# A change to a kernel

A Trainium2 kernel in Tile for eight cores. Each change is traced through the code before it is run; then its result is given, and at the end why.

## The inputs

From the reference program:

~~~python
kernel_name = 'mk_xattn_ffn_d1_seqx_r4_490dae'
~~~

The reference program's inputs, by name, type and shape, before any split over the cores:

~~~text
x: bfloat16 [2, 1024, 256]
ctx_1024: bfloat16 [2, 77, 256]
L0_xattn_W_attn: bfloat16 [256, 768]
L0_xattn_b_attn: bfloat16 [768]
L0_xattn_W_proj: bfloat16 [256, 256]
L0_xattn_b_proj: bfloat16 [256]
L0_ffn_W_fc: bfloat16 [1024, 256]
L0_ffn_ln_w: bfloat16 [1024]
L0_ffn_ln_b: bfloat16 [1024]
L0_ffn_W_proj: bfloat16 [256, 1024]
~~~

## The kernel

This version passes the check below.

~~~python
from contextlib import ExitStack
from concourse import bass, mybir
BF = mybir.dt.bfloat16
F32 = mybir.dt.float32
I32 = mybir.dt.int32
AL = mybir.AluOpType
AF = mybir.ActivationFunctionType
AX = mybir.AxisListType
EXT = 80
NK = 9
NEG = -1e30
UNITS = [[[0, 1], [2, 3, 4]], [[0, 1], [2, 3], [4, 5], [6, 7, 8]]]
def input_shard_spec():
    return {"x": ("core_a", None, None), "ctx_1024": ("core_a", None, None)}
def kernel(tc, ins, outs):
    nc = tc.nc
    with ExitStack() as es:
        Kern(tc, nc, ins, outs[0], es).run()
class Kern:
    def __init__(self, tc, nc, ins, out, es):
        self.tc, self.nc, self.ins, self.out = tc, nc, ins, out
        self.cp = es.enter_context(tc.sbuf_pool(name="const", bufs=1))
        self.wk = es.enter_context(tc.sbuf_pool(name="work", bufs=3))
        self.pp = es.enter_context(tc.sbuf_pool(name="pt", bufs=4))
        self.ps_s = es.enter_context(tc.psum_pool(name="ps_s", bufs=2))
        self.ps_a = es.enter_context(tc.psum_pool(name="ps_a", bufs=1))
        self.ps_m = es.enter_context(tc.psum_pool(name="ps_m", bufs=3))
    def ct(self, shape, dt, name):
        return self.cp.tile(shape, dt, name=name)
    def pm(self):
        return self.ps_m.tile([128, 512], F32, name="pm")
    def loads(self):
        nc, ins, ct = self.nc, self.ins, self.ct
        x, ctx, b_attn = ins["x"], ins["ctx_1024"], ins["L0_xattn_b_attn"]
        w_proj = ins["L0_xattn_W_proj"]
        self.xt = ct([128, 8, 256], BF, "xt")
        xv = x[0].rearrange("(t p) d -> p t d", p=128)
        def xl(eng, t2):
            eng.dma_start(out=self.xt[:, 2 * t2:2 * t2 + 2, :], in_=xv[:, 2 * t2:2 * t2 + 2, :])
        self.wa = ct([128, 2, 768], BF, "wa")
        self.brow = ct([4, 128], BF, "brow")
        self.ctxs = ct([77, 256], BF, "ctxs")
        self.bv = ct([128, 256], BF, "bv")
        self.wTf = ct([128, 2, 1024], BF, "wTf")
        self.wTo = ct([128, 8, 256], BF, "wTo")
        self.wp = ct([128, 4, 256], BF, "wp")
        self.lnr = ct([16, 128], BF, "lnr")
        xl(nc.sync, 0)
        nc.scalar.dma_start(out=self.brow[:], in_=b_attn[0:512].rearrange("(t p) -> t p", p=128))
        xl(nc.sync, 1)
        nc.scalar.dma_start(out=self.ctxs[:], in_=ctx[0])
        nc.sync.dma_start(out=self.wa[:], in_=ins["L0_xattn_W_attn"].rearrange("(k p) c -> p k c", p=128))
        xl(nc.scalar, 2)
        nc.sync.dma_start(out=self.bv[:], in_=b_attn[512:768].rearrange("(o c) -> o c", o=1).broadcast_to([128, 256]))
        xl(nc.scalar, 3)
        nc.sync.dma_start_transpose(out=self.wTf[:], in_=ins["L0_ffn_W_fc"][:, :])
        nc.sync.dma_start_transpose(out=self.wTo[:], in_=ins["L0_ffn_W_proj"][:, :])
        nc.sync.dma_start(out=self.lnr[0:8, :], in_=ins["L0_ffn_ln_w"].rearrange("(t p) -> t p", p=128))
        nc.sync.dma_start(out=self.lnr[8:16, :], in_=ins["L0_ffn_ln_b"].rearrange("(t p) -> t p", p=128))
        nc.vector.memset(self.wp[:].rearrange("p a b -> p (a b)").bitcast(F32), 0.0)
        wpv = w_proj.rearrange("(g h r) d -> h r g d", g=4, h=4, r=16)
        for h in range(4):
            nc.sync.dma_start(out=self.wp[32 * h:32 * h + 16, :, :], in_=wpv[h])
        nc.sync.dma_start(out=self.wp[16:17, 0, :], in_=ins["L0_xattn_b_proj"].rearrange("(o c) -> o c", o=1))
    def consts(self):
        nc, ct = self.nc, self.ct
        IS = self.IS = ct([128, 160], BF, "IS")
        self.ident = IS[:, 0:128]
        nc.gpsimd.memset(IS[:, 0:128], 1.0)
        nc.gpsimd.affine_select(out=IS[:, 0:128], in_=IS[:, 0:128], pattern=[[1, 128]], compare_op=AL.is_equal, fill=0.0, base=0, channel_multiplier=-1)
        pidx = ct([128, 1], I32, "pidx")
        nc.gpsimd.iota(pidx[:], pattern=[[0, 1]], base=0, channel_multiplier=1)
        xi = ct([128, 211], F32, "xi")
        nc.gpsimd.iota(xi[:], pattern=[[1, 211]], base=-84, channel_multiplier=0, allow_small_or_imprecise_dtypes=True)
        ii = ct([128, 2, 32], F32, "ii")
        nc.gpsimd.iota(ii[:], pattern=[[0, 2], [1, 32]], base=0, channel_multiplier=0, allow_small_or_imprecise_dtypes=True)
        self.mhalf = ct([128, 2], F32, "mhalf")
        nc.gpsimd.memset(self.mhalf[:], -0.5)
        j = self.j = nc.gpsimd.partition_id() % 4
        nc.gpsimd.tensor_copy(out=IS[:, 128:160], in_=IS[:, 0:128].rearrange("p (g u) -> p g u", u=4)[:, :, bass.ds(j, 1)])
        V = self.V = ct([128, NK, 16, 32], BF, "V")
        Vi = V[:].rearrange("p k h c -> p (k h c)").bitcast(I32)
        nc.vector.memset(Vi[:, 0:1280], 0x3F803F80)
        self.xnT = ct([128, 2, 1152], BF, "xnT")
        self.KT = ct([128, 2, 1152], BF, "KT")
        nc.vector.memset(self.xnT[:, :, 0:EXT], 0.0)
        nc.vector.memset(self.xnT[:, :, 1104:1152], 0.0)
        nc.vector.memset(self.KT[:, :, 64:EXT], 0.0)
        nc.vector.memset(self.KT[:, :, 1104:1152], 0.0)
        nc.vector.memset(self.KT[:, :, 592:640], 0.0)
        nc.vector.memset(self.xnT[:, :, 592:640], 0.0)
        nc.vector.memset(Vi[:, 1280:2304], 0x3F803F80)
        c32i = ct([128, 2], I32, "c32i")
        nc.vector.tensor_single_scalar(c32i[:, 0:1], pidx[:], 31, op=AL.bitwise_and)
        nc.vector.tensor_scalar(out=c32i[:, 1:2], in0=pidx[:], scalar1=4, scalar2=1, op0=AL.logical_shift_right, op1=AL.bitwise_and)
        cf = ct([128, 4], F32, "cf")
        nc.vector.tensor_scalar(out=cf[:, 0:1], in0=c32i[:, 0:1], scalar1=4.0, scalar2=None, op0=AL.mult)
        nc.vector.tensor_copy(out=cf[:, 1:2], in_=c32i[:, 0:1])
        nc.vector.tensor_copy(out=cf[:, 3:4], in_=c32i[:, 1:2])
        nc.vector.tensor_scalar(out=cf[:, 2:3], in0=cf[:, 3:4], scalar1=-1.0, scalar2=1.0, op0=AL.mult, op1=AL.add)
        self.pmk = ct([128, 2, 128], BF, "pmk")
        nc.vector.tensor_copy(out=self.pmk[:], in_=cf[:, 2:4].unsqueeze(2).broadcast_to([128, 2, 128]))
        lx = ct([128, 211], F32, "lx")
        nc.vector.tensor_scalar(out=lx[:], in0=xi[:], scalar1=cf[:, 0:1], scalar2=None, op0=AL.subtract)
        la = ct([128, 211], F32, "la")
        nc.vector.tensor_single_scalar(la[:], lx[:], 0.0, op=AL.is_ge)
        self.lext = ct([128, 211], BF, "lext")
        nc.vector.scalar_tensor_tensor(out=self.lext[:], in0=lx[:], scalar=3.0, in1=la[:], op0=AL.is_le, op1=AL.mult)
        self.R = ct([128, 2, 32], BF, "R")
        nc.vector.tensor_scalar(out=self.R[:], in0=ii[:], scalar1=cf[:, 1:2], scalar2=NEG, op0=AL.is_le, op1=AL.mult)
        self.ones = ct([128, 32], BF, "ones")
        nc.vector.memset(self.ones[:], 1.0)
        self.LL = ct([128, 208], BF, "LL")
        self.rowm = ct([128, 2], F32, "rowm")
    def consts2(self):
        nc, ct = self.nc, self.ct
        nc.gpsimd.tensor_copy(out=self.LL[:], in_=self.lext[:, bass.ds(3 - self.j, 208)])
        rowm = self.rowm
        nc.gpsimd.memset(rowm[:], 1.0)
        nc.gpsimd.affine_select(out=rowm[:, 0:1], in_=rowm[:, 0:1], pattern=[[0, 1]], compare_op=AL.is_ge, fill=0.0, base=-80, channel_multiplier=1)
        nc.gpsimd.affine_select(out=rowm[:, 1:2], in_=rowm[:, 1:2], pattern=[[0, 1]], compare_op=AL.is_ge, fill=0.0, base=76, channel_multiplier=-1)
        onec0 = ct([128, 1], F32, "onec0")
        nc.gpsimd.tensor_tensor(out=onec0[:], in0=rowm[:, 0:1], in1=rowm[:, 1:2], op=AL.add)
        nc.gpsimd.tensor_copy(out=self.V[:, 0, :, 16:32], in_=onec0[:].unsqueeze(1).broadcast_to([128, 16, 16]))
    def ln_stats(self, tp):
        nc = self.nc
        st = self.wk.tile([128, 2, 6], F32, name="st")
        mv = self.wk.tile([128, 2, 2], F32, name="mv")
        for q in range(2):
            nc.vector.bn_stats(out=st[:, q, :], in_=self.xt[:, 2 * tp + q, :])
        for q in range(2):
            nc.vector.bn_aggr(out=mv[:, q, :], in_=st[:, q, :])
        ve = self.wk.tile([128, 2], F32, name="ve")
        nc.vector.tensor_scalar_add(ve[:], mv[:, :, 1], 1e-5)
        rs = self.wk.tile([128, 2], F32, name="rs")
        nc.gpsimd.tensor_tensor(out=rs[:], in0=ve[:], in1=self.mhalf[:], op=AL.pow)
        self.lnd[tp] = (mv, rs)
    def ln_apply(self, tp):
        nc = self.nc
        mv, rs = self.lnd[tp]
        for q in range(2):
            t = 2 * tp + q
            xn = self.wk.tile([128, 256], BF, name="xn")
            nc.vector.tensor_scalar(out=xn[:], in0=self.xt[:, t, :], scalar1=mv[:, q, 0:1], scalar2=rs[:, q:q + 1], op0=AL.subtract, op1=AL.mult)
            pt = self.pm()
            for hf in range(2):
                nc.tensor.matmul(pt[:, 160 * hf:160 * hf + 160], lhsT=xn[:, 128 * hf:128 * hf + 128], rhs=self.IS[:], start=True, stop=True)
            ptv = pt[:, 0:320].rearrange("p (h c) -> p h c", h=2)
            nc.scalar.copy(out=self.xnT[:, :, EXT + 128 * t:EXT + 128 * t + 128], in_=ptv[:, :, 0:128])
            nc.scalar.copy(out=self.xqT[:, :, 32 * t:32 * t + 32], in_=ptv[:, :, 128:160])
    def k_proj(self, n, hf, eng="act"):
        nc = self.nc
        pk = self.pm()
        for kd in range(2):
            nc.tensor.matmul(pk[:], lhsT=self.wa[:, kd, 256 + 128 * hf:384 + 128 * hf], rhs=self.xnT[:, kd, EXT + 512 * n:EXT + 512 * n + 512], start=(kd == 0), stop=(kd == 1))
        o = self.KT[:, hf, EXT + 512 * n:EXT + 512 * n + 512]
        if eng == "act":
            nc.scalar.activation(out=o, in_=pk[:], func=AF.Identity, bias=self.bcol[:, 2 + hf:3 + hf])
        else:
            nc.vector.tensor_scalar(out=o, in0=pk[:], scalar1=self.bcol[:, 2 + hf:3 + hf], scalar2=None, op0=AL.add)
    def q_proj(self, n):
        nc = self.nc
        pq = self.pm()
        for hf in range(2):
            for kd in range(2):
                nc.tensor.matmul(pq[:, 128 * hf:128 * hf + 128], lhsT=self.wa[:, kd, 128 * hf:128 * hf + 128], rhs=self.xqT[:, kd, 128 * n:128 * n + 128], start=(kd == 0), stop=(kd == 1))
        for hf in range(2):
            nc.vector.scalar_tensor_tensor(out=self.QT[:, hf, :, 128 * n:128 * n + 128], in0=pq[:, 128 * hf:128 * hf + 128].unsqueeze(1).broadcast_to([128, 2, 128]),
                                           scalar=self.bcol[:, hf:hf + 1], in1=self.pmk[:], op0=AL.add, op1=AL.mult)
    def v_proj(self, ks):
        nc = self.nc
        pv = self.pm()
        for q, k in enumerate(ks):
            o = pv[:, 256 * q:256 * q + 256]
            for kd in range(2):
                nc.tensor.matmul(o, lhsT=self.xnT[:, kd, 128 * k:128 * k + 128], rhs=self.wa[:, kd, 512:768], start=(kd == 0), stop=(kd == 1 and k != 0))
            if k == 0:
                nc.tensor.matmul(o, lhsT=self.IS[0:77, 0:128], rhs=self.ctxs[:], start=False, stop=True)
            bvt = self.bv
            if k == 0:
                bvt = self.ct([128, 256], BF, "bv0")
                nc.vector.tensor_scalar(out=bvt[:], in0=self.bv[:], scalar1=self.rowm[:, 0:1], scalar2=None, op0=AL.mult)
            nc.vector.tensor_tensor(out=self.V[:, k, :, 0:16], in0=o.rearrange("p (h c) -> p h c", h=16), in1=bvt[:].rearrange("p (h c) -> p h c", h=16), op=AL.add)
    def kwin(self, s, k):
        lo, hi = 128 * s, 128 * s + 128
        i0 = 0 if k == 0 else 32 * k - 20
        return max(lo, i0), hi, i0
    def s_unit(self, s, g, ui):
        nc = self.nc
        u = UNITS[s][ui]
        hf = g // 2
        wins = [self.kwin(s, k) for k in u]
        offs, o = [], 0
        for a, b, _ in wins:
            offs.append(o)
            o += 2 * (b - a)
        sps = self.ps_s.tile([128, 2, 512], F32, name="sps")
        for q, k in enumerate(u):
            a, b, i0 = wins[q]
            n = b - a
            ml, mh = max(a, i0), min(b, i0 + 32)
            for pi in range(2):
                r = (2 * g + pi) % 4
                rs_ = slice(32 * r, 32 * r + 32)
                ov = sps[:, pi, offs[q]:offs[q] + 2 * n].rearrange("p (h c) -> p h c", h=2)
                nc.tensor.matmul(ov, lhsT=self.KT[rs_, hf, 128 * k:128 * k + 128], rhs=self.QT[rs_, hf, :, a:b], start=(q == 0), stop=False, skip_group_check=True)
            if mh > ml:
                for pi in range(2):
                    r = (2 * g + pi) % 4
                    rs_ = slice(32 * r, 32 * r + 32)
                    ov = sps[:, pi, offs[q]:offs[q] + 2 * n].rearrange("p (h c) -> p h c", h=2)
                    LLs = self.LL[rs_, 0:128] if k == 0 else self.LL[rs_, 80:208]
                    nc.tensor.matmul(ov[:, :, ml - a:mh - a], lhsT=LLs, rhs=self.R[rs_, :, ml - i0:mh - i0], start=False, stop=False, skip_group_check=True)
        self.su[(s, g, ui)] = (sps, wins, offs, o)
    def exp_unit(self, s, g, ui):
        sps, wins, offs, o = self.su[(s, g, ui)]
        P = self.pp.tile([128, 2, 512], BF, name="P")
        self.nc.scalar.activation(out=P[:, :, 0:o], in_=sps[:, :, 0:o], func=AF.Exp, scale=0.25)
        self.pu[(s, g, ui)] = P
    def pv_unit(self, s, g, ui):
        nc = self.nc
        _, wins, offs, o = self.su[(s, g, ui)]
        P = self.pu[(s, g, ui)]
        u = UNITS[s][ui]
        kl = NK if s else 5
        for q, k in enumerate(u):
            a, b, i0 = wins[q]
            n = b - a
            for h in range(4):
                pi, par = h // 2, h % 2
                pv = P[:, pi, offs[q] + par * n:offs[q] + par * n + n]
                nc.tensor.matmul(self.acc[32 * h:32 * h + 32, g, a - 128 * s:b - 128 * s], lhsT=self.V[:, k, 4 * g + h, :], rhs=pv, start=(k == 0), stop=(k == kl - 1), skip_group_check=True, tile_position=(0, 32 * h))
    def norm(self, s, g):
        nc = self.nc
        rec = self.wk.tile([128, 128], F32, name="rec")
        nc.vector.reciprocal(out=rec[:], in_=self.acc[:, g, :])
        rec2 = self.wk.tile([128, 128], F32, name="rec2")
        nc.vector.stream_shuffle(out=rec2[:], in_=rec[:], mask=[16] * 32)
        nc.vector.tensor_tensor(out=self.yT[:, s, g, :], in0=self.acc[:, g, :], in1=rec2[:], op=AL.mult)
    def wq_gamma(self, w, wid):
        nc = self.nc
        wf = w[:].rearrange("p a b -> p (a b)")
        ab = self.ct([128, 2048], BF, "wabs%d" % wid)
        nc.vector.tensor_single_scalar(ab[:].bitcast(I32), wf.bitcast(I32), 0x7FFF7FFF, op=AL.bitwise_and)
        pg = self.pm()
        for c in range(4):
            nc.tensor.matmul(pg[32 * c:32 * c + 32, :], lhsT=self.ones[:], rhs=ab[:, 512 * c:512 * c + 512], start=True, stop=True, tile_position=(0, 32 * c))
        gs = self.ct([128, 1], F32, "gs%d" % wid)
        nc.vector.tensor_reduce(out=gs[:], in_=pg[:], axis=AX.X, op=AL.add)
        return gs
    def wq_thr(self, gs, wid):
        nc = self.nc
        p2 = self.pm()
        nc.tensor.matmul(p2[:, 0:1], lhsT=self.q32[:], rhs=gs[:], start=True, stop=True)
        th = self.ct([128, 2], F32, "th%d" % wid)
        nc.vector.tensor_scalar(out=th[:, 0:1], in0=p2[:, 0:1], scalar1=1.0 / (1024 * 256), scalar2=1e-6, op0=AL.mult, op1=AL.add)
        nc.vector.tensor_single_scalar(th[:, 1:2], th[:, 0:1], -0.5, op=AL.mult)
        nc.vector.tensor_single_scalar(th[:, 0:1], th[:, 0:1], 0.5, op=AL.mult)
        return th
    def wq_tern(self, w, th, wid, out):
        nc = self.nc
        wf = w[:].rearrange("p a b -> p (a b)")
        qa = self.ct([128, 2048], BF, "qa%d" % wid)
        qb = self.ct([128, 2048], BF, "qb%d" % wid)
        nc.vector.tensor_scalar(out=qa[:], in0=wf, scalar1=th[:, 0:1], scalar2=None, op0=AL.is_gt)
        nc.vector.tensor_scalar(out=qb[:], in0=wf, scalar1=th[:, 1:2], scalar2=None, op0=AL.is_lt)
        nc.gpsimd.tensor_tensor(out=out[:].rearrange("p a b -> p (a b)"), in0=qa[:], in1=qb[:], op=AL.subtract)
    def wconst(self):
        nc, ct = self.nc, self.ct
        self.q32 = ct([128, 128], F32, "q32")
        nc.gpsimd.memset(self.q32[:], 1.0 / 32.0)
    def lnw_cols(self):
        nc = self.nc
        pl = self.pm()
        nc.tensor.matmul(pl[:, 0:16], lhsT=self.lnr[:], rhs=self.IS[0:16, 0:16], start=True, stop=True)
        self.lwb = self.ct([128, 16], F32, "lwb")
        nc.vector.tensor_copy(out=self.lwb[:], in_=pl[:, 0:16])
        self.lbr = self.ct([128, 8, 32], BF, "lbr")
        nc.vector.tensor_copy(out=self.lbr[:], in_=self.lwb[:, 8:16].unsqueeze(2).broadcast_to([128, 8, 32]))
    def wpr_scale(self):
        nc = self.nc
        for ht in range(8):
            nc.vector.tensor_scalar(out=self.wpr[:, ht, 0:256], in0=self.wqT[:, ht, :], scalar1=self.lwb[:, ht:ht + 1], scalar2=None, op0=AL.mult)
    def wcol(self):
        nc = self.nc
        pc = self.pm()
        for r in range(2):
            for c in range(4):
                ht = 4 * r + c
                nc.tensor.matmul(pc[32 * c:32 * c + 32, 0:256], lhsT=self.ones[:], rhs=self.wpr[:, ht, 0:256], start=(r == 0), stop=(r == 1), tile_position=(0, 32 * c), skip_group_check=True)
        pb = self.pm()
        for r in range(2):
            for c in range(4):
                ht = 4 * r + c
                nc.tensor.matmul(pb[32 * c:32 * c + 32, 0:256], lhsT=self.lbr[:, ht, :], rhs=self.wqT[:, ht, :], start=(r == 0), stop=(r == 1), tile_position=(0, 32 * c), skip_group_check=True)
        cs = self.ct([128, 512], F32, "cs")
        nc.vector.tensor_copy(out=cs[:, 0:256], in_=pc[:, 0:256])
        nc.vector.tensor_copy(out=cs[:, 256:512], in_=pb[:, 0:256])
        self.cs = cs
    def wcol2(self):
        nc = self.nc
        p2 = self.pm()
        nc.tensor.matmul(p2[:], lhsT=self.q32[:], rhs=self.cs[:], start=True, stop=True)
        self.cneg = self.ct([128, 256], F32, "cneg")
        nc.vector.tensor_scalar(out=self.cneg[:], in0=p2[:, 0:256], scalar1=-1.0, scalar2=None, op0=AL.mult)
        self.bW = self.ct([128, 256], F32, "bW")
        nc.vector.tensor_copy(out=self.bW[:], in_=p2[:, 256:512])
    def post_a(self, s):
        nc = self.nc
        px = self.pm()
        self.px = getattr(self, "px", {})
        self.px[s] = px
        nc.tensor.matmul(px[:, 0:256], lhsT=self.ident, rhs=self.xown[:, s, :], start=True, stop=False, skip_group_check=True)
        for g in range(4):
            nc.tensor.matmul(px[:, 0:256], lhsT=self.yT[:, s, g, :], rhs=self.wp[:, g, :], start=False, stop=(g == 3), skip_group_check=True)
        st = self.wk.tile([128, 6], F32, name="st1")
        nc.vector.bn_stats(out=st[:], in_=px[:, 0:256])
        mv = self.wk.tile([128, 2], F32, name="mv1")
        nc.vector.bn_aggr(out=mv[:], in_=st[:])
        ve = self.wk.tile([128, 1], F32, name="ve1")
        nc.vector.tensor_scalar_add(ve[:], mv[:, 1:2], 1e-5)
        rs = self.wk.tile([128, 1], F32, name="rs1")
        nc.gpsimd.tensor_tensor(out=rs[:], in0=ve[:], in1=self.mhalf[:, 0:1], op=AL.pow)
        self.pa[s] = (mv, rs)
    def post_b(self, s, act):
        nc = self.nc
        px = self.px[s]
        mv, rs = self.pa[s]
        xn = self.wk.tile([128, 256], BF, name="xn1")
        nc.vector.tensor_scalar(out=xn[:], in0=px[:, 0:256], scalar1=mv[:, 0:1], scalar2=rs[:], op0=AL.subtract, op1=AL.mult)
        pt = px
        for hf in range(2):
            nc.tensor.matmul(pt[:, 256 + 128 * hf:384 + 128 * hf], lhsT=xn[:, 128 * hf:128 * hf + 128], rhs=self.ident, start=True, stop=True, skip_group_check=True)
        x2T = self.wk.tile([128, 2, 128], BF, name="x2T")
        (nc.scalar.copy if act else nc.vector.tensor_copy)(out=x2T[:, 0, :], in_=pt[:, 256:384])
        nc.vector.tensor_copy(out=x2T[:, 1, :], in_=pt[:, 384:512])
        xb = self.ct([128, 256], F32, "xb%d" % s)
        nc.vector.tensor_tensor(out=xb[:], in0=px[:, 0:256], in1=self.bW[:], op=AL.add)
        self.pb_[s] = (x2T, xb)
    def post_c(self, s):
        nc = self.nc
        x2T, xb = self.pb_[s]
        ph = [self.pm(), self.pm()]
        for hb in range(2):
            for q in range(4):
                ht = hb * 4 + q
                for kd in range(2):
                    nc.tensor.matmul(ph[hb][:, 128 * q:128 * q + 128], lhsT=self.wqf[:, kd, 128 * ht:128 * ht + 128], rhs=x2T[:, kd, :], start=(kd == 0), stop=(kd == 1))
        self.ph[s] = ph
    def post_d(self, s):
        nc = self.nc
        gT = self.ct([128, 8, 128], BF, "gT%d" % s)
        for hb in range(2):
            nc.scalar.activation(out=gT[:, 4 * hb:4 * hb + 4, :], in_=self.ph[s][hb][:].rearrange("p (a b) -> p a b", a=4), func=AF.Gelu)
        self.gT[s] = gT
    def post_e(self, s, dst):
        nc = self.nc
        gT = self.gT[s]
        x2T, xb = self.pb_[s]
        pp = self.ps_s.tile([128, 2, 512], F32, name="sps")
        po, pg = pp[:, 0, :], pp[:, 1, :]
        for ht in range(8):
            nc.tensor.matmul(po[:, 0:257], lhsT=gT[:, ht, :], rhs=self.wpr[:, ht, 0:257], start=(ht == 0), stop=(ht == 7))
            nc.tensor.matmul(pg[:, 0:128], lhsT=gT[:, ht, :], rhs=gT[:, ht, :], start=(ht == 0), stop=(ht == 7))
        mu = self.wk.tile([128, 4], F32, name="mu")
        junk = self.wk.tile([128, 128], F32, name="junk")
        nc.vector.tensor_scalar(out=mu[:, 0:1], in0=po[:, 256:257], scalar1=1.0 / 1024, scalar2=None, op0=AL.mult)
        nc.vector.tensor_tensor(out=mu[:, 2:3], in0=mu[:, 0:1], in1=mu[:, 0:1], op=AL.mult)
        nc.vector.scalar_tensor_tensor(out=junk[:], in0=pg[:, 0:128], scalar=1.0 / 1024, in1=self.ident, op0=AL.mult, op1=AL.mult, accum_out=mu[:, 1:2])
        nc.vector.tensor_scalar(out=mu[:, 3:4], in0=mu[:, 1:2], scalar1=mu[:, 2:3], scalar2=1e-5, op0=AL.subtract, op1=AL.add)
        rs2 = self.wk.tile([128, 1], F32, name="rs2")
        nc.gpsimd.tensor_tensor(out=rs2[:], in0=mu[:, 3:4], in1=self.mhalf[:, 0:1], op=AL.pow)
        t1 = self.wk.tile([128, 256], F32, name="t1")
        nc.vector.scalar_tensor_tensor(out=t1[:], in0=self.cneg[:], scalar=mu[:, 0:1], in1=po[:, 0:256], op0=AL.mult, op1=AL.add)
        nc.vector.scalar_tensor_tensor(out=dst, in0=t1[:], scalar=rs2[:], in1=xb[:], op0=AL.mult, op1=AL.add)
    def run(self):
        tc, nc, ct = self.tc, self.nc, self.ct
        self.lnd, self.su, self.pu = {}, {}, {}
        self.pa, self.pb_, self.ph, self.gT = {}, {}, {}, {}
        outt = [ct([128, 256], BF, "outt%d" % s) for s in range(2)]
        recv = [ct([128, 8, 256], BF, "recv%d" % s) for s in range(2)]
        self.yT = ct([128, 2, 4, 128], BF, "yT")
        self.xqT = ct([128, 2, 256], BF, "xqT")
        self.QT = ct([128, 2, 2, 256], BF, "QT")
        self.bcol = ct([128, 4], F32, "bcol")
        self.wqf = ct([128, 2, 1024], BF, "wqf")
        self.wqT = ct([128, 8, 256], BF, "wqT")
        self.wpr = ct([128, 8, 258], BF, "wpr")
        self.acc = self.ps_a.tile([128, 4, 128], F32, name="acc")
        self.xown = ct([128, 2, 256], BF, "xown")
        x = self.ins["x"]
        with tc.manual_schedule():
            self.loads()
            self.consts()
            self.ln_stats(0)
            self.ln_stats(1)
            pb = self.pm()
            nc.tensor.matmul(pb[:, 0:4], lhsT=self.brow[:], rhs=self.IS[0:4, 0:4], start=True, stop=True)
            nc.scalar.copy(out=self.bcol[:], in_=pb[:, 0:4])
            pc = self.pm()
            for hf in range(2):
                nc.tensor.matmul(pc[:, 77 * hf:77 * hf + 77], lhsT=self.ctxs[:, 128 * hf:128 * hf + 128], rhs=self.IS[0:77, 0:77], start=True, stop=True)
            nc.scalar.copy(out=self.KT[:, :, 0:77], in_=pc[:, 0:154].rearrange("p (h c) -> p h c", h=2))
            self.ln_apply(0)
            self.ln_stats(2)
            self.ln_apply(1)
            self.consts2()
            self.ln_stats(3)
            self.k_proj(0, 0)
            self.q_proj(0)
            self.s_unit(0, 0, 0)
            self.exp_unit(0, 0, 0)
            self.v_proj([0, 1])
            self.s_unit(0, 0, 1)
            self.exp_unit(0, 0, 1)
            self.v_proj([2, 3])
            self.pv_unit(0, 0, 0)
            self.k_proj(0, 1, "dve")
            self.v_proj([4])
            nc.gpsimd.dma_start(out=self.xown[:], in_=x[0].rearrange("(s p u) d -> p s u d", s=2, u=4)[:, :, bass.ds(self.j, 1), :])
            self.wconst()
            units = [(0, g, u) for g in range(4) for u in range(2)] + [(1, g, u) for g in range(4) for u in range(4)]
            fill = {}
            def at(i, f, *a):
                fill.setdefault(i, []).append((f, a))
            at(0, self.ln_apply, 2)
            at(1, self.ln_apply, 3)
            at(2, self.q_proj, 1)
            at(2, self.k_proj, 1, 0)
            at(3, self.v_proj, [5, 6])
            at(4, self.v_proj, [7, 8])
            at(5, self.k_proj, 1, 1, "dve")
            at(7, self.v_proj, [4])
            st = {}
            at(7, lambda: st.update(g0=self.wq_gamma(self.wTo, 0)))
            at(8, lambda: st.update(t0=self.wq_thr(st["g0"], 0)))
            at(8, self.lnw_cols)
            at(9, lambda: self.wq_tern(self.wTo, st["t0"], 0, self.wqT))
            at(10, lambda: st.update(g1=self.wq_gamma(self.wTf, 1)))
            at(11, lambda: st.update(t1=self.wq_thr(st["g1"], 1)))
            at(11, lambda: self.wq_tern(self.wTf, st["t1"], 1, self.wqf))
            at(12, self.wpr_scale)
            at(13, self.wcol)
            at(14, self.wcol2)
            at(14, lambda: nc.gpsimd.memset(self.wpr[:, :, 256:258], 1.0))
            at(16, self.post_a, 0)
            at(18, self.post_b, 0, False)
            at(20, self.post_c, 0)
            n = len(units)
            for i in range(n):
                if i + 2 < n:
                    self.s_unit(*units[i + 2])
                    self.exp_unit(*units[i + 2])
                if i > 0:
                    self.pv_unit(*units[i])
                s, g, u = units[i]
                if u == len(UNITS[s]) - 1:
                    self.norm(s, g)
                for f, a in fill.get(i, []):
                    f(*a)
            outv = self.out.rearrange("b (s p u) d -> s b p u d", s=2, u=4)
            def store(s):
                for b in range(2):
                    eng = nc.sync if b == 0 else nc.scalar
                    eng.dma_start(out=outv[s, b], in_=recv[s][:, 4 * b:4 * b + 4, :])
            self.post_a(1)
            self.post_d(0)
            self.post_b(1, True)
            self.post_e(0, outt[0][:])
            with tc.collective(replica_groups=[list(range(8))], shared_outs=[recv[0][:], recv[1][:]], sems=2) as cc:
                i0 = cc.remote_dma_broadcast_einops(recv[0][:], outt[0][:], remote_sem=cc.sems[0], repeat="R p f -> S p R f")
                self.post_c(1)
                self.post_d(1)
                self.post_e(1, outt[1][:])
                i1 = cc.remote_dma_broadcast_einops(recv[1][:], outt[1][:], remote_sem=cc.sems[1], repeat="R p f -> S p R f")
                cc.wait_inc(cc.sems[0], i0, acquire=[recv[0][:]])
                store(0)
                cc.wait_inc(cc.sems[1], i1, acquire=[recv[1][:]])
                store(1)
~~~

## The check

Each version is built for the chip and then run in the instruction-level simulator with its race detector on. The run must end, and the outputs must be finite and agree with the reference within bounds. A version can fail by a data race, a semaphore race, a deadlock, NaN or inf, wrong values, a read of memory that it has not written, or a refusal by the build. The simulator fills memory that was never written with NaN and refuses most reads of bytes that still belong to an earlier tile. Tile gives a tile its slot at its first write; tiles of one tag take their slots in the order in which the code first writes them, while other ready work may be reordered; a deadlock over slots is found when the kernel is built.

## Change 1, to the kernel above

~~~diff
--- before.py
+++ after.py
@@ -23,8 +23,8 @@
         self.wk = es.enter_context(tc.sbuf_pool(name="work", bufs=3))
         self.pp = es.enter_context(tc.sbuf_pool(name="pt", bufs=4))
         self.ps_s = es.enter_context(tc.psum_pool(name="ps_s", bufs=2))
-        self.ps_a = es.enter_context(tc.psum_pool(name="ps_a", bufs=1))
-        self.ps_m = es.enter_context(tc.psum_pool(name="ps_m", bufs=3))
+        self.ps_a = es.enter_context(tc.psum_pool(name="ps_a", bufs=2))
+        self.ps_m = es.enter_context(tc.psum_pool(name="ps_m", bufs=2))
     def ct(self, shape, dt, name):
         return self.cp.tile(shape, dt, name=name)
     def pm(self):
@@ -40,19 +40,23 @@
         self.wa = ct([128, 2, 768], BF, "wa")
         self.brow = ct([4, 128], BF, "brow")
         self.ctxs = ct([77, 256], BF, "ctxs")
-        self.bv = ct([128, 256], BF, "bv")
+        self.bvv = ct([128, 3, 256], BF, "bvv")
         self.wTf = ct([128, 2, 1024], BF, "wTf")
         self.wTo = ct([128, 8, 256], BF, "wTo")
         self.wp = ct([128, 4, 256], BF, "wp")
         self.lnr = ct([16, 128], BF, "lnr")
+        self.ones_f = ct([1, 2], F32, "ones_f")
+        nc.vector.memset(self.ones_f[:], 0.0)
         xl(nc.sync, 0)
         nc.scalar.dma_start(out=self.brow[:], in_=b_attn[0:512].rearrange("(t p) -> t p", p=128))
         xl(nc.sync, 1)
         nc.scalar.dma_start(out=self.ctxs[:], in_=ctx[0])
         nc.sync.dma_start(out=self.wa[:], in_=ins["L0_xattn_W_attn"].rearrange("(k p) c -> p k c", p=128))
         xl(nc.scalar, 2)
-        nc.sync.dma_start(out=self.bv[:], in_=b_attn[512:768].rearrange("(o c) -> o c", o=1).broadcast_to([128, 256]))
+        nc.sync.dma_start(out=self.bvv[:], in_=b_attn[512:768].rearrange("(o q c) -> o q c", o=1, q=1).broadcast_to([128, 3, 256]))
         xl(nc.scalar, 3)
+        dmy = ct([1, 2], F32, "dmy")
+        nc.scalar.activation(out=dmy[:], in_=self.ones_f[:], func=AF.Exp)
         nc.sync.dma_start_transpose(out=self.wTf[:], in_=ins["L0_ffn_W_fc"][:, :])
         nc.sync.dma_start_transpose(out=self.wTo[:], in_=ins["L0_ffn_W_proj"][:, :])
         nc.sync.dma_start(out=self.lnr[0:8, :], in_=ins["L0_ffn_ln_w"].rearrange("(t p) -> t p", p=128))
@@ -66,21 +70,27 @@
         nc, ct = self.nc, self.ct
         IS = self.IS = ct([128, 160], BF, "IS")
         self.ident = IS[:, 0:128]
+        V = self.V = ct([128, NK, 16, 32], BF, "V")
+        self.Vi = V[:].rearrange("p k h c -> p (k h c)").bitcast(I32)
+        pidx = ct([128, 1], I32, "pidx")
+        nc.gpsimd.iota(pidx[:], pattern=[[0, 1]], base=0, channel_multiplier=1)
         nc.gpsimd.memset(IS[:, 0:128], 1.0)
         nc.gpsimd.affine_select(out=IS[:, 0:128], in_=IS[:, 0:128], pattern=[[1, 128]], compare_op=AL.is_equal, fill=0.0, base=0, channel_multiplier=-1)
-        pidx = ct([128, 1], I32, "pidx")
-        nc.gpsimd.iota(pidx[:], pattern=[[0, 1]], base=0, channel_multiplier=1)
         xi = ct([128, 211], F32, "xi")
         nc.gpsimd.iota(xi[:], pattern=[[1, 211]], base=-84, channel_multiplier=0, allow_small_or_imprecise_dtypes=True)
         ii = ct([128, 2, 32], F32, "ii")
         nc.gpsimd.iota(ii[:], pattern=[[0, 2], [1, 32]], base=0, channel_multiplier=0, allow_small_or_imprecise_dtypes=True)
         self.mhalf = ct([128, 2], F32, "mhalf")
         nc.gpsimd.memset(self.mhalf[:], -0.5)
+        rowm = self.rowm = ct([128, 2], F32, "rowm")
+        nc.gpsimd.memset(rowm[:], 1.0)
+        nc.gpsimd.affine_select(out=rowm[:, 0:1], in_=rowm[:, 0:1], pattern=[[0, 1]], compare_op=AL.is_ge, fill=0.0, base=-80, channel_multiplier=1)
+        nc.gpsimd.affine_select(out=rowm[:, 1:2], in_=rowm[:, 1:2], pattern=[[0, 1]], compare_op=AL.is_ge, fill=0.0, base=76, channel_multiplier=-1)
+        self.onec0 = ct([128, 1], F32, "onec0")
+        nc.gpsimd.tensor_tensor(out=self.onec0[:], in0=rowm[:, 0:1], in1=rowm[:, 1:2], op=AL.add)
         j = self.j = nc.gpsimd.partition_id() % 4
         nc.gpsimd.tensor_copy(out=IS[:, 128:160], in_=IS[:, 0:128].rearrange("p (g u) -> p g u", u=4)[:, :, bass.ds(j, 1)])
-        V = self.V = ct([128, NK, 16, 32], BF, "V")
-        Vi = V[:].rearrange("p k h c -> p (k h c)").bitcast(I32)
-        nc.vector.memset(Vi[:, 0:1280], 0x3F803F80)
+        nc.gpsimd.memset(self.Vi[:, 0:512], 0x3F803F80)
         self.xnT = ct([128, 2, 1152], BF, "xnT")
         self.KT = ct([128, 2, 1152], BF, "KT")
         nc.vector.memset(self.xnT[:, :, 0:EXT], 0.0)
@@ -89,7 +99,8 @@
         nc.vector.memset(self.KT[:, :, 1104:1152], 0.0)
         nc.vector.memset(self.KT[:, :, 592:640], 0.0)
         nc.vector.memset(self.xnT[:, :, 592:640], 0.0)
-        nc.vector.memset(Vi[:, 1280:2304], 0x3F803F80)
+        self.ones = ct([128, 32], BF, "ones")
+        nc.vector.memset(self.ones[:], 1.0)
         c32i = ct([128, 2], I32, "c32i")
         nc.vector.tensor_single_scalar(c32i[:, 0:1], pidx[:], 31, op=AL.bitwise_and)
         nc.vector.tensor_scalar(out=c32i[:, 1:2], in0=pidx[:], scalar1=4, scalar2=1, op0=AL.logical_shift_right, op1=AL.bitwise_and)
@@ -108,20 +119,15 @@
         nc.vector.scalar_tensor_tensor(out=self.lext[:], in0=lx[:], scalar=3.0, in1=la[:], op0=AL.is_le, op1=AL.mult)
         self.R = ct([128, 2, 32], BF, "R")
         nc.vector.tensor_scalar(out=self.R[:], in0=ii[:], scalar1=cf[:, 1:2], scalar2=NEG, op0=AL.is_le, op1=AL.mult)
-        self.ones = ct([128, 32], BF, "ones")
-        nc.vector.memset(self.ones[:], 1.0)
         self.LL = ct([128, 208], BF, "LL")
-        self.rowm = ct([128, 2], F32, "rowm")
     def consts2(self):
         nc, ct = self.nc, self.ct
         nc.gpsimd.tensor_copy(out=self.LL[:], in_=self.lext[:, bass.ds(3 - self.j, 208)])
-        rowm = self.rowm
-        nc.gpsimd.memset(rowm[:], 1.0)
-        nc.gpsimd.affine_select(out=rowm[:, 0:1], in_=rowm[:, 0:1], pattern=[[0, 1]], compare_op=AL.is_ge, fill=0.0, base=-80, channel_multiplier=1)
-        nc.gpsimd.affine_select(out=rowm[:, 1:2], in_=rowm[:, 1:2], pattern=[[0, 1]], compare_op=AL.is_ge, fill=0.0, base=76, channel_multiplier=-1)
-        onec0 = ct([128, 1], F32, "onec0")
-        nc.gpsimd.tensor_tensor(out=onec0[:], in0=rowm[:, 0:1], in1=rowm[:, 1:2], op=AL.add)
-        nc.gpsimd.tensor_copy(out=self.V[:, 0, :, 16:32], in_=onec0[:].unsqueeze(1).broadcast_to([128, 16, 16]))
+        nc.gpsimd.tensor_copy(out=self.V[:, 0, :, 16:32], in_=self.onec0[:].unsqueeze(1).broadcast_to([128, 16, 16]))
+        nc.gpsimd.memset(self.Vi[:, 512:1280], 0x3F803F80)
+    def consts3(self):
+        nc = self.nc
+        nc.vector.tensor_scalar(out=self.bvv[:, 0, :], in0=self.bvv[:, 0, :], scalar1=self.rowm[:, 0:1], scalar2=None, op0=AL.mult)
     def ln_stats(self, tp):
         nc = self.nc
         st = self.wk.tile([128, 2, 6], F32, name="st")
@@ -130,10 +136,8 @@
             nc.vector.bn_stats(out=st[:, q, :], in_=self.xt[:, 2 * tp + q, :])
         for q in range(2):
             nc.vector.bn_aggr(out=mv[:, q, :], in_=st[:, q, :])
-        ve = self.wk.tile([128, 2], F32, name="ve")
-        nc.vector.tensor_scalar_add(ve[:], mv[:, :, 1], 1e-5)
         rs = self.wk.tile([128, 2], F32, name="rs")
-        nc.gpsimd.tensor_tensor(out=rs[:], in0=ve[:], in1=self.mhalf[:], op=AL.pow)
+        nc.gpsimd.tensor_scalar(out=rs[:], in0=mv[:, :, 1], scalar1=1e-5, scalar2=-0.5, op0=AL.add, op1=AL.pow)
         self.lnd[tp] = (mv, rs)
     def ln_apply(self, tp):
         nc = self.nc
@@ -173,14 +177,13 @@
         for q, k in enumerate(ks):
             o = pv[:, 256 * q:256 * q + 256]
             for kd in range(2):
-                nc.tensor.matmul(o, lhsT=self.xnT[:, kd, 128 * k:128 * k + 128], rhs=self.wa[:, kd, 512:768], start=(kd == 0), stop=(kd == 1 and k != 0))
+                nc.tensor.matmul(o, lhsT=self.xnT[:, kd, 128 * k:128 * k + 128], rhs=self.wa[:, kd, 512:768], start=(kd == 0), stop=(kd == 1 and k != 0), skip_group_check=True)
             if k == 0:
-                nc.tensor.matmul(o, lhsT=self.IS[0:77, 0:128], rhs=self.ctxs[:], start=False, stop=True)
-            bvt = self.bv
-            if k == 0:
-                bvt = self.ct([128, 256], BF, "bv0")
-                nc.vector.tensor_scalar(out=bvt[:], in0=self.bv[:], scalar1=self.rowm[:, 0:1], scalar2=None, op0=AL.mult)
-            nc.vector.tensor_tensor(out=self.V[:, k, :, 0:16], in0=o.rearrange("p (h c) -> p h c", h=16), in1=bvt[:].rearrange("p (h c) -> p h c", h=16), op=AL.add)
+                nc.tensor.matmul(o, lhsT=self.IS[0:77, 0:128], rhs=self.ctxs[:], start=False, stop=True, skip_group_check=True)
+        n = len(ks)
+        b0 = 0 if ks[0] == 0 else 1
+        nc.vector.tensor_tensor(out=self.V[:, ks[0]:ks[0] + n, :, 0:16], in0=pv[:, 0:256 * n].rearrange("p (t h c) -> p t h c", t=n, h=16),
+                                in1=self.bvv[:, b0:b0 + n, :].rearrange("p t (h c) -> p t h c", h=16), op=AL.add)
     def kwin(self, s, k):
         lo, hi = 128 * s, 128 * s + 128
         i0 = 0 if k == 0 else 32 * k - 20
@@ -223,20 +226,26 @@
         P = self.pu[(s, g, ui)]
         u = UNITS[s][ui]
         kl = NK if s else 5
+        if ui == 0:
+            self.acc[(s, g)] = self.ps_a.tile([128, 512], F32, name="acc")
+        acc = self.acc[(s, g)]
         for q, k in enumerate(u):
             a, b, i0 = wins[q]
             n = b - a
             for h in range(4):
                 pi, par = h // 2, h % 2
                 pv = P[:, pi, offs[q] + par * n:offs[q] + par * n + n]
-                nc.tensor.matmul(self.acc[32 * h:32 * h + 32, g, a - 128 * s:b - 128 * s], lhsT=self.V[:, k, 4 * g + h, :], rhs=pv, start=(k == 0), stop=(k == kl - 1), skip_group_check=True, tile_position=(0, 32 * h))
+                nc.tensor.matmul(acc[32 * h:32 * h + 32, a - 128 * s:b - 128 * s], lhsT=self.V[:, k, 4 * g + h, :], rhs=pv, start=(k == 0), stop=(k == kl - 1), skip_group_check=True, tile_position=(0, 32 * h))
     def norm(self, s, g):
         nc = self.nc
-        rec = self.wk.tile([128, 128], F32, name="rec")
-        nc.vector.reciprocal(out=rec[:], in_=self.acc[:, g, :])
-        rec2 = self.wk.tile([128, 128], F32, name="rec2")
-        nc.vector.stream_shuffle(out=rec2[:], in_=rec[:], mask=[16] * 32)
-        nc.vector.tensor_tensor(out=self.yT[:, s, g, :], in0=self.acc[:, g, :], in1=rec2[:], op=AL.mult)
+        acc = self.acc[(s, g)]
+        yq = self.wk.tile([128, 4, 32], F32, name="yq")
+        nc.vector.transpose(out=yq[:].rearrange("p b c -> p (b c)"), in_=acc[:, 0:128])
+        rec = self.wk.tile([128, 4], F32, name="rec")
+        nc.vector.reciprocal(out=rec[:], in_=yq[:, :, 16])
+        yn = self.wk.tile([128, 4, 32], BF, name="yn")
+        nc.vector.tensor_tensor(out=yn[:], in0=yq[:], in1=rec[:].unsqueeze(2).broadcast_to([128, 4, 32]), op=AL.mult)
+        nc.vector.transpose(out=self.yT[:, s, g, :], in_=yn[:].rearrange("p b c -> p (b c)"))
     def wq_gamma(self, w, wid):
         nc = self.nc
         wf = w[:].rearrange("p a b -> p (a b)")
@@ -307,7 +316,7 @@
         nc.vector.tensor_copy(out=self.bW[:], in_=p2[:, 256:512])
     def post_a(self, s):
         nc = self.nc
-        px = self.pm()
+        px = self.ps_a.tile([128, 512], F32, name="acc")
         self.px = getattr(self, "px", {})
         self.px[s] = px
         nc.tensor.matmul(px[:, 0:256], lhsT=self.ident, rhs=self.xown[:, s, :], start=True, stop=False, skip_group_check=True)
@@ -386,7 +395,7 @@
         self.wqf = ct([128, 2, 1024], BF, "wqf")
         self.wqT = ct([128, 8, 256], BF, "wqT")
         self.wpr = ct([128, 8, 258], BF, "wpr")
-        self.acc = self.ps_a.tile([128, 4, 128], F32, name="acc")
+        self.acc = {}
         self.xown = ct([128, 2, 256], BF, "xown")
         x = self.ins["x"]
         with tc.manual_schedule():
@@ -406,17 +415,19 @@
             self.ln_apply(1)
             self.consts2()
             self.ln_stats(3)
+            self.q_proj(0)
             self.k_proj(0, 0)
-            self.q_proj(0)
+            self.consts3()
             self.s_unit(0, 0, 0)
             self.exp_unit(0, 0, 0)
             self.v_proj([0, 1])
             self.s_unit(0, 0, 1)
             self.exp_unit(0, 0, 1)
             self.v_proj([2, 3])
+            nc.gpsimd.memset(self.Vi[:, 1280:2304], 0x3F803F80)
             self.pv_unit(0, 0, 0)
+            self.v_proj([4])
             self.k_proj(0, 1, "dve")
-            self.v_proj([4])
             nc.gpsimd.dma_start(out=self.xown[:], in_=x[0].rearrange("(s p u) d -> p s u d", s=2, u=4)[:, :, bass.ds(self.j, 1), :])
             self.wconst()
             units = [(0, g, u) for g in range(4) for u in range(2)] + [(1, g, u) for g in range(4) for u in range(4)]
~~~

### Trace

1. The diff, in order.
 - Pools: `ps_a` 1 to 2 bufs, `ps_m` 3 to 2.
 - `loads`: `bv` becomes `bvv` [128,3,256] filled by one broadcast DMA. `ones_f` and `dmy` [1,2] are added, with a dummy Exp on ScalarE.
 - `consts`: `V`, `Vi`, `pidx`, `rowm`, `onec0` and `ones` move earlier. The ones fill of `V` moves to GpSimd in three pieces: 0:512, then 512:1280 in `consts2`, then 1280:2304 in `run`.
 - `consts3`: scales `bvv[:, 0, :]` by `rowm`.
 - `ln_stats`: one GpSimd `tensor_scalar` (add, pow) replaces `ve` plus `tensor_tensor`.
 - `v_proj`: one add for all of `ks`, with group checks skipped.
 - `pv_unit`: an `acc` tile per (s, g).
 - `norm`: transpose, reciprocal, multiply, transpose.
 - `post_a`: `px` takes tag `acc`.
 - `run`: `q_proj(0)` before `k_proj(0, 0)`, and `v_proj([4])` before `k_proj(0, 1, "dve")`.

2. PSUM space. `sps` is [128,2,512] F32, so 2 banks, times 2 bufs gives 4. `acc` is [128,512] F32, 1 bank times 2 gives 2. `pm` is 1 bank times 2. The sum is 8 banks of 8, which fits exactly.

3. Can two `pm` slots deadlock? The largest holder is `post_c`, which takes two at once.
 - At i=20, `post_c(0)` needs both. The last earlier user is `wcol2` at i=14, whose `p2` is drained by `cneg` and `bW`.
 - From i=20 to 23 only `s_unit`, `exp_unit`, `pv_unit` and `norm` follow, and none takes `pm`. Then `post_a(1)` takes `acc`, not `pm`, and `post_d(0)` drains both ph tiles.
 - `post_c(1)` comes after that.
 - `wcol` at i=13 takes `pc` and `pb`, and both are drained by the `cs` copies before `wcol2` takes one.
 - The opening pair `pb`, `pc` is drained by ScalarE copies issued before `ln_apply(0)`.
 No wait points forward in the program.

4. The `acc` tag with two slots.
 - `acc(0,0)` is made before the loop, since `pv_unit(0, 0, 0)` has ui=0; i=0 skips `pv_unit`, and i=1 adds ui=1 and runs `norm`.
 - At i=2 `acc(0,1)` takes the second slot; at i=4 `acc(0,2)` takes the first, which `norm` at i=1 released.
 - Middle: i=12 makes `acc(1,1)`, normed at i=15. At i=16 `acc(1,2)` is written first, then `post_a(0)` writes `px[0]` in the slot of `acc(1,1)`.
 - `post_b(0)` at i=18 makes the last read of `px[0]`, through `xb`. At i=20 `acc(1,3)` needs a slot and takes that one.
 - Last: `post_a(1)` takes the slot of `acc(1,2)`, normed at i=19.
 Every release is issued before the claim that needs it.

5. Accumulation bits. `start=(k == 0)` in quadrant h clears that bank and quadrant only, as the Trainium skill's PSUM page says. Each head writes its own 32 partitions. The k=0 window is `max(lo, 0)` to `hi`, all 128 columns for s=0 and s=1, so every column that `norm` reads is written. Later windows start at 32k-20: for k=4 and s=0, columns 108 to 127 accumulate. No other group now shares the bank.

6. Does `norm` still compute the same thing? The VectorE page gives a grid of independently transposed 32×32 blocks.
 - `yq[32h+r, b, c] = acc[32h+c, 32b+r]`. Index c=16 is the first denominator row of the head, since V columns 16:32 hold ones.
 - `rec` is [128,4], one per query, and the multiply broadcasts over c.
 - The second transpose puts `yn[32h+r, b, c]` at `yT[32h+c, s, g, 32b+r]`, the old layout.
 - Row 16 becomes d·(1/d), about 1, which `wp[16:17, 0, :]` needs for `b_proj`. The other rows up to 31 are finite and meet zeros in `wp`.
 - Dtypes match within each transpose: F32 to F32, BF to BF. VectorE may read F32 PSUM. The skill's path table names only SBUF sources for this transpose but states no ban on PSUM, so a small doubt about legality stays.

7. Who writes the ones in `V`? A block k is 16·32 BF, 256 int32.
 - 0:512 covers k=0,1, filled in `consts`; 512:1280 covers k=2..4, filled in `consts2` before `v_proj([2, 3])`; 1280:2304 covers k=5..8, filled before the loop, while `v_proj([5, 6])` comes at i=3.
 - Total 2304 = 9·256.
 - The fill 0:512 precedes the `onec0` copy into `V[:, 0, :, 16:32]`, so it does not erase the mask.
 - Tile orders these overlapping writes on GpSimd and VectorE.
 - The value 0x3F803F80 has set bits from 29 down to 7, 23 bits, exact even if passed through fp32.

8. `rowm` and `onec0`. The first column is 1 for p≥80, the second for p≤76; their sum is 0 on 77 to 79 only. The moved lines are unchanged, and `consts3` reads after them.

9. Bias in `v_proj`.
 - For [0,1], b0=0 selects slices 0 and 1: masked, then plain. `consts3` is issued before `v_proj([0, 1])`.
 - For [2,3], b0=1 selects 1:3. For [4], n=1 selects 1:2. All are inside 3.
 - Shapes are [128,n,16,16] on all three operands, three free dimensions, which fits a 3-D pattern. One input is PSUM, one SBUF.
 - Does the second `start=True` spoil the first half? It clears bits, not data, and the k=0 group has already finished. This closes.

10. `ln_stats`: `mv[:, :, 1]` plus 1e-5, to the power -0.5, is the old formula. All operands are SBUF, legal for GpSimd. `mhalf` still serves `post_a` and `post_e`.

11. Dummy Exp: `ones_f` is set to 0.0 before the read; `dmy` is never read. The result is 1.0.

12. Reordered calls. `q_proj(0)` reads `xqT[..., 0:128]`, written by `ln_apply(0)` and `(1)` for t=0..3. `v_proj([4])` early reads `xnT` 512:640, of which 592:640 is zeroed in `consts`. `KT` half 1 is first read by g=2, at i=2 through units[4], after `k_proj(0, 1, "dve")`. No stale name survives: `self.bv`, `bv0` and `ve` have no remaining readers.

13. Weighing. No fault was met. The riskiest new access is the transpose of `acc[:, 0:128]` out of PSUM with its slot reused by `px`. Its data are complete by the k=0 full-width writes, and the slot order of step 4 closes the reuse. What remains is a builder restriction on the transpose or the GpSimd pow form. The forecast is that it passes.

Verdict before the run: it passes the check (chance of passing: 83 in 100).

### Result

The version was refused by the build.

~~~text
AssertionError: tensor_scalar on nc.gpsimd: op0=add and op1=pow must each be one of bypass, add, subtract, mult, max, min, is_equal, is_gt, is_ge, is_le, is_lt, the Pool engine's TENSOR_SCALAR op set (neuron-cc: NCC_IXCG966 "Instruction engine check failed (Pool)"; a bit-vector op pair is a Vector-engine-only form there, NCC_IBIR766). not_equal and the bit-vector ops run on nc.vector.tensor_scalar; divide, pow, mod and abs_max on neither engine's tensor_scalar
~~~

## Trying a fix

The message refuses a `tensor_scalar` on `nc.gpsimd` with op0=add and op1=pow, because pow is outside the Pool set that it lists. The only such call is the new line in `ln_stats`, which fuses adding 1e-5 and raising to -0.5. Step 10 checked its formula and memory; the operator set decides. Pow is on neither engine's `tensor_scalar`, so moving the call to VectorE would not help. A repair must take the power through `tensor_tensor` against `self.mhalf`, the form that the passing kernel used and that `post_a` and `post_e` still use. The add may stay on GpSimd, since add and bypass are listed, which keeps the change's removal of this work from VectorE. No other GpSimd `tensor_scalar` is printed.

~~~diff
--- before.py
+++ after.py
@@ -138,5 +138,7 @@
             nc.vector.bn_aggr(out=mv[:, q, :], in_=st[:, q, :])
         rs = self.wk.tile([128, 2], F32, name="rs")
-        nc.gpsimd.tensor_scalar(out=rs[:], in0=mv[:, :, 1], scalar1=1e-5, scalar2=-0.5, op0=AL.add, op1=AL.pow)
+        ve = self.wk.tile([128, 2], F32, name="ve")
+        nc.gpsimd.tensor_scalar(out=ve[:], in0=mv[:, :, 1], scalar1=1e-5, scalar2=None, op0=AL.add)
+        nc.gpsimd.tensor_tensor(out=rs[:], in0=ve[:], in1=self.mhalf[:], op=AL.pow)
         self.lnd[tp] = (mv, rs)
     def ln_apply(self, tp):
~~~

The add is in the listed set, and the power returns to a form that built before, with the same [128, 2] operands. `ve` costs three slots of 8 bytes of data each and is read at once, so no slot wait can close a cycle. The refusal came before the later lines were tried, so the PSUM transpose in `norm` and the integer memsets on GpSimd may still be refused. The traced slot orders hold, which favours a pass. Chance of passing: 82 in 100.

The patched version passed the check.

The run confirms that the build accepts the GpSimd `add` with `scalar2=None` and the `tensor_tensor` power, and that the outputs agree; the patched version was not run on a chip. The patch cures the fault. It gives up the single fused instruction and brings back the tile `ve`, while the add stays off VectorE. The same add could instead go back to VectorE as `tensor_scalar_add`, the kernel's earlier form. Two sentences before the run were off. "A repair must take the power through `tensor_tensor`" is too strict: the Trainium skill's ScalarE page names another way to this root, a VectorE reciprocal followed by a `Sqrt` activation, which was not tried here. Not all the integer memsets on GpSimd are later lines either: the first, over `self.Vi[:, 0:512]`, stands in `consts`, before the first `ln_stats`.

## Why change 1 failed

The rule that decides comes from the message: an op is allowed per instruction form and per engine, and each of the two ops of a Pool `tensor_scalar` is tested by itself. Before the change `ln_stats` was protected by its split form, `nc.vector.tensor_scalar_add` into `ve` and then a Pool `tensor_tensor` with `self.mhalf`, which is not held to that list.

On a chip. The build refuses this version, so no program exists and nothing reaches a chip.

The trace in hindsight. Step 10 went wrong. It checked the formula and the memory, then ended "All operands are SBUF, legal for GpSimd." Operand placement was taken for legality of the whole instruction; the ops themselves were never tested. Step 13 named "the GpSimd pow form" as a remaining risk and still forecast a pass.

The printed code gave a warning: every other `pow` is a Pool `tensor_tensor` with a tile of -0.5, in the old `ln_stats`, in `post_a` and in `post_e`, and no `tensor_scalar` of the kernel before the change uses it. That shows the form was new, though not that it was banned; the op list itself stands only in the message.

Step 6's doubt about the PSUM transpose did not come true: the patched version still has it and passed. Step 4's claim that every release is issued before the claim holds on a recount. Step 5's "Later windows start at 32k-20" leaves out the clamp `max(lo, i0)` in `kwin`: for s=1 the windows of k=1 to k=4 start at column 128; its conclusion does not change.

To carry over. For every `tensor_scalar`, whether newly fused, rewritten or moved to another engine, check each of `op0` and `op1` against the op set of that instruction on that engine; `pow` accepted in a GpSimd `tensor_tensor` does not carry over to `tensor_scalar` on GpSimd or on VectorE.
